# A change to a kernel

A Trainium2 kernel in raw Bass for eight cores. Each change is traced through the code before it is run; then its result is given, and at the end why.

## The inputs

From the reference program:

~~~python
kernel_name = 'mk_decoder_preln_d1_seqx_r8_67efe1'
~~~

The reference program's inputs, by name, type and shape, before any split over the cores:

~~~text
x: float32 [8, 256, 128]
ctx_1024: float32 [8, 256, 128]
mask_SxS2_ff0: float32 [256, 256]
L0_attn_qk_w: float32 [128, 256]
L0_attn_qk_b: float32 [256]
L0_attn_v_w: float32 [128, 128]
L0_attn_cproj_w: float32 [128, 128]
L0_attn_resid_gain: float32 [1, 16, 1, 1]
L0_attn_skip_gain: float32 [1, 16, 1, 1]
L0_attn_centre_gain: float32 [1, 16, 1, 1]
L0_xattn_qkv_base_w: float32 [384, 384]
L0_xattn_qkv_spline_w: float32 [384, 384, 8]
L0_xattn_qkv_scaler: float32 [384, 384]
L0_xattn_out_base_w: float32 [128, 128]
L0_xattn_out_spline_w: float32 [128, 128, 8]
L0_xattn_out_scaler: float32 [128, 128]
L0_ffn_w_gate: int32 [384, 128]
L0_ffn_w_up: int32 [384, 128]
L0_ffn_w_down: int32 [128, 384]
~~~

## The kernel

This version passes the check below. Parts that the changes do not touch are left out, as marked.

~~~python
from contextlib import ExitStack
import numpy as np
import concourse.bass as bass
from concourse import mybir
from concourse.alu_op_type import AluOpType as ALU
ACT = mybir.ActivationFunctionType
F32 = mybir.dt.float32
F32R = mybir.dt.float32r
BF16 = mybir.dt.bfloat16
I32 = mybir.dt.int32
AX = mybir.AxisListType
CORES, S, D, H = 8, 256, 128, 16
P = 128
NT = S // P
HD = D // H
HL = 4
HG = H // HL
FIRST_ADDED = 2
HALVES = 2
ROWS = P // HL
QROWS = 3 * HD
KROWS = QROWS + 2
NB = 8
KP = NB + 1
FT = 3
LEAST = -3.0e38
NEG = -1.0e30
EPS = 1e-5
H_GRID = 0.4
SCALE = 1.0 / float(np.sqrt(HD))
RSQRT_MAGIC = float(0x5F3759DF)
CUBIC = 3.0 / 8.0
RSQRT_SCALE = -0.5 * CUBIC**3
PLANE_ORDER = [k + n for k in range(NB // 2) for n in (0, NB // 2)]
POOL_PLANES = 4
def constants():
# ... lines 37 to 52 left out
    blocks = np.tile(np.repeat(np.eye(HG), P, axis=1), (2, 1))
# ... lines 54 to 69 left out
    def by_tile(a):
        a = np.tile(np.repeat(a, 2, axis=1).T, (H, 1)).reshape(P, NT, 1, P)
        return np.concatenate([a * SCALE, a], axis=2)
# ... lines 73 to 79 left out
COL, COLS, CAUSAL, SEL, ROPE, UNIFORM, BLOCKS = constants()
NCOL = COLS.shape[1]
class Event:
    def __init__(self, sem, per=1, unit=1):
        self.sem, self.per, self.unit = sem, per, unit
    def at(self, t, n=None):
        return (t * self.per + (self.per if n is None else n)) * self.unit
def build(nc, a, out):
    with ExitStack() as ctx:
        def sb(name, shape, dt=F32):
            return ctx.enter_context(nc.sbuf_tensor(name, shape, dt))
        def sem(name):
            return ctx.enter_context(nc.semaphore(name))
        def event(name, per=1, unit=1):
            return Event(sem(name), per, unit)
        def await_(eng, ev, t, n=None):
            eng.wait_ge(ev.sem, ev.at(t, n))
        banks = [ctx.enter_context(nc.psum_tensor(f"bank{n}", [P, 512], F32)) for n in range(8)]
        first = sb("first", [P, S + P + NCOL])
        x = first[:, 0:S].rearrange("p (t d) -> p t d", t=NT)
        ident = first[:, S:S + P]
        def col(name):
            c = S + P + COL[name]
            return first[:, c:c + 1]
        bias_in = sb("bias_in", [2 * HG, 2 * P + HG * P])
        bias, blocks = bias_in[:, 0:2 * P], bias_in[:, 2 * P:]
        w_stack = sb("w_stack", [P, 2, HG, P])
        attn_w = sb("attn_w", [P, 2 * D + 3 * H])
        vw, w_proj = attn_w[:, 0:D], attn_w[:, D:2 * D]
        gains = attn_w[:, 2 * D:].rearrange("p (n h) -> p n h", n=3)
        uniform = sb("uniform", [P, NT, S])
        causal_f = sb("causal_f", [P, 2, P])
        ctx_t = sb("ctx_t", [P, S])
        scaler = sb("scaler", [P, 3, 3 * D])
        base = sb("base", [P, 3, 3 * D])
        spl = sb("spl", [P, 3, NB, 3 * D])
        sel_f = sb("sel_f", [P, 4, P])
        rope_c = sb("rope_c", [P, P + 4 * S])
        rope_rot = rope_c[:, 0:P]
        cos, sin = (rope_c[:, P + n * 2 * S:P + (n + 1) * 2 * S].rearrange("p (t s q) -> p t (s q)", t=NT, s=2) for n in range(2))
        mask_q = sb("mask_q", [P, NT, S])
        mask_t = sb("mask_t", [P, NT, S])
        out_w = sb("out_w", [P, KP + 1, D])
        ffn_i = sb("ffn_i", [P, 3, FT * P], I32)
        ident_r = sb("ident_r", [P, P], F32R)
        ident_b = sb("ident_b", [P, P], BF16)
        causal_b = sb("causal_b", [P, 2, P], BF16)
        sel_r = sb("sel_r", [P, 4, HG, P], F32R)
        bias_hl = sb("bias_hl", [2 * HG, 2 * P], F32R)
        bias_low = sb("bias_low", [2 * HG, 2 * P])
        blocks_r = sb("blocks_r", [2 * HG, HG * P], F32R)
        wv2 = sb("wv2", [P, 2, D])
        wv_skip = sb("wv_skip", [P, D])
        def kan_w(n, c):
            return spl[:, n, c] if c < NB else base[:, n]
        kan_wo = sb("kan_wo", [P, KP, D])
        ffn_w = sb("ffn_w", [P, 3, FT * P])
        mask_k = sb("mask_k", [P, 2, NT, S], F32R)
        ld = {n: sem("ld_" + n) for n in ("first", "bias", "stack", "attn", "uniform", "causal", "ctx", "scaler", "base",
                                          "sel", "rope", "mask_q", "mask_t", "out", "ffn")}
        ld_spl = [[sem(f"ld_spl{r}_{c}") for c in range(2)] for r in range(3)]
        cast = sem("cast")
        bias_rounded = sem("bias_rounded")
        bias_lowered = sem("bias_lowered")
        bias_split = sem("bias_split")
        blocks_cast = sem("blocks_cast")
        small_w = sem("small_w")
        sel_ready = sem("sel_ready")
        mask_ready = sem("mask_ready")
        ctx_scaled = sem("ctx_scaled")
        ctx_v_scaled = sem("ctx_v_scaled")
        ctx_v_scaled_dve = sem("ctx_v_scaled_dve")
        base_summed = sem("base_summed")
        kan_w_ready = [sem(f"kan_w_ready{n}") for n in range(2)]
        out_w_ready = sem("out_w_ready")
        ffn_ready = sem("ffn_ready")
        ones_set = sem("ones_set")
        def keep_clock(pe, n, bank):
            for _ in range(n):
                nc.tensor.matmul(bank[:], ident_b[:], causal_b[:, 0].unsqueeze(1).broadcast_to([P, HG, P]),
                                 start=True, stop=True, skip_group_check=True)
        class Norm:
            def __init__(self, name, bank_of):
                self.bank_of = bank_of
                self.v = [sb(f"{name}_v{t}", [P, 15]) for t in range(NT)]
                self.xn = [sb(f"{name}_xn{t}", [P, D]) for t in range(NT)]
                self.xt = sb(f"{name}_xt", [P, NT, P])
                self.step = [sem(f"{name}_step{t}") for t in range(NT)]
                self.normed = event(name + "_normed")
                self.turned = event(name + "_turned")
                self.out = event(name + "_out")
            def dve(self, dve, tiles):
                def parts(t):
                    v = self.v[t]
                    return [v[:, 0:6], v[:, 6:8], v[:, 6:7], v[:, 7:8]] + [v[:, n:n + 1] for n in range(8, 15)]
                for t in tiles:
                    stats = parts(t)[0]
                    nc.vector.bn_stats(stats, x[:, t]).then_inc(self.step[t], 1)
                for t in tiles:
                    stats, mean_var = parts(t)[0:2]
                    dve.wait_ge(self.step[t], 1)
                    nc.vector.bn_aggr(mean_var, stats).then_inc(self.step[t], 1)
                for t in tiles:
                    _, _, mean, var, v_eps, r0, w, cubic, r1, prod, r2 = parts(t)
                    dve.wait_ge(self.step[t], 2)
                    nc.vector.tensor_scalar(v_eps, var, EPS, None, ALU.add).then_inc(self.step[t], 1)
                for t in tiles:
                    _, _, mean, var, v_eps, r0, w, cubic, r1, prod, r2 = parts(t)
                    dve.wait_ge(self.step[t], 3)
                    nc.vector.tensor_scalar(r0.bitcast(I32), v_eps.bitcast(I32), -0.5, RSQRT_MAGIC, ALU.mult, ALU.add).then_inc(self.step[t], 1)
                for t in tiles:
                    _, _, mean, var, v_eps, r0, w, cubic, r1, prod, r2 = parts(t)
                    dve.wait_ge(self.step[t], 4)
                    nc.vector.tensor_scalar(w, r0, v_eps, r0, ALU.mult, ALU.mult).then_inc(self.step[t], 1)
                for t in tiles:
                    _, _, mean, var, v_eps, r0, w, cubic, r1, prod, r2 = parts(t)
                    dve.wait_ge(self.step[t], 5)
                    nc.vector.tensor_scalar(cubic, w, 10.0 / 3.0, w, ALU.subtract, ALU.mult).then_inc(self.step[t], 1)
                for t in tiles:
                    _, _, mean, var, v_eps, r0, w, cubic, r1, prod, r2 = parts(t)
                    dve.wait_ge(self.step[t], 6)
                    nc.vector.tensor_scalar(r1, cubic, 5.0, r0, ALU.add, ALU.mult).then_inc(self.step[t], 1)
                for t in tiles:
                    _, _, mean, var, v_eps, r0, w, cubic, r1, prod, r2 = parts(t)
                    dve.wait_ge(self.step[t], 7)
                    nc.vector.tensor_scalar(prod, r1, v_eps, r1, ALU.mult, ALU.mult).then_inc(self.step[t], 1)
                for t in tiles:
                    _, _, mean, var, v_eps, r0, w, cubic, r1, prod, r2 = parts(t)
                    dve.wait_ge(self.step[t], 8)
                    nc.vector.tensor_scalar(r2, prod, 3.0 / CUBIC**2, r1, ALU.subtract, ALU.mult).then_inc(self.step[t], 1)
                for t in tiles:
                    _, _, mean, var, v_eps, r0, w, cubic, r1, prod, r2 = parts(t)
                    dve.wait_ge(self.step[t], 9)
                    nc.vector.tensor_scalar(self.xn[t][:], x[:, t], mean, r2, ALU.subtract, ALU.mult).then_inc(self.normed.sem, 1)
            def pe(self, pe, t):
                await_(pe, self.normed, t)
                nc.tensor.transpose(self.bank_of[t][:, 0:P], self.xn[t][:], ident).then_inc(self.turned.sem, 1)
            def act(self, act, t):
                await_(act, self.turned, t)
                nc.scalar.activation(self.xt[:, t], self.bank_of[t][:, 0:P], ACT.Copy, scale=RSQRT_SCALE).then_inc(self.out.sem, 1)
        probs = [sb(f"probs{n}", [P, NT * HG * P]) for n in range(2)]
        o_lane = [sb(f"o_lane{t}", [P, HL, P]) for t in range(NT)]
# ... lines 222 to 225 left out
        class Attention:
            def __init__(self, name, causal, score_banks, turn_bank, out_banks, flip_banks):
                self.causal = causal
                self.sign = 1.0 if causal else -1.0
                self.score_banks, self.turn_bank, self.out_banks, self.flip_banks = score_banks, turn_bank, out_banks, flip_banks
                self.q_stack = sb(name + "_q_stack", [P, NT, HG, P], F32R)
                self.k_stack = sb(name + "_k_stack", [P, NT, HG, P], F32R)
                self.v_aug = sb(name + "_v_aug", [P, NT, H, ROWS])
                self.row_max = [sb(f"{name}_row_max{t}", [P, H]) for t in range(NT)]
                self.max_hi, self.max_lo = max_hi, max_lo
                self.probs = probs
                self.o_lane, self.rsum, self.o_tok = o_lane, rsum, o_tok
                self.o_feat = sb(name + "_o_feat", [P, NT, P])
                self.q_ready = event(name + "_q_ready")
                self.k_ready = event(name + "_k_ready")
                self.v_ready = event(name + "_v_ready")
                self.parts = [len(self.max_parts(t, 0)) * HL for t in range(NT)]
                self.s_ready = [event(f"{name}_s_ready{t}") for t in range(NT)]
                self.s_max = [event(f"{name}_s_max{t}") for t in range(NT)]
                self.m_turned = event(name + "_m_turned", HALVES)
                self.m_hi = event(name + "_m_hi", HALVES)
                self.m_lo = event(name + "_m_lo", HALVES)
                self.m_placed = [event(f"{name}_m_placed{half}", 2, 16) for half in range(HALVES)]
                self.unmasked = event(name + "_unmasked")
                self.mask_added = event(name + "_mask_added")
                self.e_ready = event(name + "_e_ready", HL)
                self.e_done = event(name + "_e_done", HL)
                self.pv = event(name + "_pv", HL)
                self.pv_out = event(name + "_pv_out", HL)
                self.o_turned = event(name + "_o_turned")
                self.o_rsum = event(name + "_o_rsum")
                self.o_norm = event(name + "_o_norm")
                self.flipped = event(name + "_flipped")
                self.flipped_out = event(name + "_flipped_out")
            def keys(self, t):
                return t + 1 if self.causal else NT
            def max_parts(self, t, lane):
                blocks = min(HG, 512 // (P * self.keys(t)))
                parts = HG // blocks
                return [(lane * parts + n, n * blocks, blocks) for n in range(parts)]
            def pe_max(self, pe, t, lane, part=None, fill=0, bank=None):
                r, n_keys = lane * ROWS, self.keys(t) * P
                for n, g0, ng in self.max_parts(t, lane) if part is None else [self.max_parts(t, lane)[part]]:
                    o = banks[n % 2][:].rearrange("p (g k) -> p g k", g=ng)
                    if lane == 0:
                        await_(pe, self.q_ready, t if self.causal else n)
                        await_(pe, self.k_ready, self.keys(t) - 1 if self.causal else n)
                    if n >= 2:
                        pe.wait_ge(self.s_max[t].sem, n - 1)
                    elif t:
                        pe.wait_ge(self.s_max[t - 1].sem, self.parts[t - 1] - 1 + n)
                    if self.causal:
                        nc.tensor.matmul(o[:, :, n_keys - P:n_keys], ident_b[:], causal_b[:, 0].unsqueeze(1).broadcast_to([P, ng, P]),
                                         start=True, stop=False, skip_group_check=True)
                    for g in range(ng):
                        last = nc.tensor.matmul(o[:, g, :].rearrange("p (t k) -> p t k", k=P), self.q_stack[r:r + QROWS, t, g0 + g, :],
                                                self.k_stack[r:r + QROWS, 0:self.keys(t), g0 + g, :],
                                                start=(g == 0 and not self.causal), stop=(g == ng - 1), skip_group_check=True)
                    last.then_inc(self.s_ready[t].sem, 1)
                    keep_clock(pe, fill, bank)
            def dve_max(self, dve, t, lane, part=None):
                for n, g0, ng in self.max_parts(t, lane) if part is None else [self.max_parts(t, lane)[part]]:
# ... lines 288 to 290 left out
                    if self.causal:
                        nc.vector.tensor_reduce(self.row_max[t][:, h:h + ng], o, AX.X, ALU.max, negate=True).then_inc(self.s_max[t].sem, 1)
                    else:
                        for g in range(ng):
                            last = nc.vector.tensor_tensor_reduce(o[:, g, :], o[:, g, :], mask_q[:, t], 1.0, LEAST, ALU.add, ALU.max,
                                                                  self.row_max[t][:, h + g:h + g + 1])
                        last.then_inc(self.s_max[t].sem, 1)
            def turned(self, t, half):
                return self.turn_bank[t][0:H // HALVES, half * P:(half + 1) * P]
            def pe_turn_max(self, pe, t, half):
                if half:
                    await_(pe, self.m_lo, t, half)
                pe.wait_ge(self.s_max[t].sem, self.parts[t] // HALVES * (half + 1))
                heads = slice(half * H // HALVES, (half + 1) * H // HALVES)
                nc.tensor.transpose(self.turned(t, half), self.row_max[t][:, heads], ident).then_inc(self.m_turned.sem, 1)
            def act_split_max(self, act, t, half):
                await_(act, self.m_turned, t, half + 1)
                nc.scalar.activation(self.max_hi[t][half][:], self.turned(t, half), ACT.Copy, scale=self.sign).then_inc(self.m_hi.sem, 1)
            def dve_split_max(self, dve, t, half):
                await_(dve, self.m_hi, t, half + 1)
                nc.vector.scalar_tensor_tensor(out=self.max_lo[t][half][:], in0=self.turned(t, half), scalar=self.sign,
                                               in1=self.max_hi[t][half][:].bitcast(F32), op0=ALU.mult, op1=ALU.subtract).then_inc(self.m_lo.sem, 1)
            def sp_place_max(self, sp, t):
                lanes = P // HALVES
                for half in range(HALVES):
                    for row, src, made in ((QROWS, self.max_hi[t][half], self.m_hi), (QROWS + 1, self.max_lo[t][half], self.m_lo)):
                        await_(sp, made, t, half + 1)
                        sp.dma_start(self.q_stack[half * lanes + row:(half + 1) * lanes:ROWS, t, :, :].bitcast(F32),
                                     src[:].bitcast(F32)).then_inc(self.m_placed[half].sem, 16)
            def bank_of(self, t, lane, kt):
                if self.keys(t) == 1:
                    return self.score_banks[lane % 2]
                return self.score_banks[(lane % 2) * NT + kt]
            def probs_of(self, lane, kt):
                return self.probs[lane % 2][:, kt * HG * P:(kt + 1) * HG * P]
            def pe_masks(self, pe, t, lane, key_tiles=range(NT)):
                n = t * HL + lane
                free = n - 1 if lane >= 2 or not self.causal else t * HL
                if free >= 1:
                    pe.wait_ge(self.e_done.sem, free)
                if self.causal and t and lane == 1:
                    pe.wait_ge(self.s_max[t].sem, self.parts[t])
                for kt in key_tiles[:self.keys(t)]:
                    if self.added_by_dve(t, lane, kt):
                        continue
                    o = self.bank_of(t, lane, kt)[:].rearrange("p (g q) -> p g q", g=HG)
                    if not self.causal:
                        for half in range(2):
                            nc.tensor.matmul(o, ident_r[:], mask_k[:, half, kt, t * P:(t + 1) * P].unsqueeze(1).broadcast_to([P, HG, P]),
                                             start=(half == 0), stop=False, skip_group_check=True)
                    elif kt == t:
                        nc.tensor.matmul(o, ident_b[:], causal_b[:, 1].unsqueeze(1).broadcast_to([P, HG, P]),
                                         start=True, stop=False, skip_group_check=True)
            def added_by_dve(self, t, lane, kt):
                return not self.causal and kt == NT - 1 and t * HL + lane >= FIRST_ADDED
            def pe_scores(self, pe, t, lane):
                if lane % (HL // HALVES) == 0:
                    await_(pe, self.m_placed[lane // (HL // HALVES)], t)
                r = lane * ROWS
                for kt in reversed(range(self.keys(t))):
                    o = self.bank_of(t, lane, kt)[:].rearrange("p (g q) -> p g q", g=HG)
                    added = self.added_by_dve(t, lane, kt)
                    masked = not added and (not self.causal or kt == t)
                    for g in range(HG):
                        last = nc.tensor.matmul(o[:, g, :], self.k_stack[r:r + KROWS, kt, g, :], self.q_stack[r:r + KROWS, t, g, :],
                                                start=(g == 0 and not masked), stop=True, skip_group_check=True)
                    if added:
                        last.then_inc(self.unmasked.sem, 1)
                last.then_inc(self.e_ready.sem, 1)
            def dve_mask(self, dve, t, lane):
                n, kt = t * HL + lane - FIRST_ADDED, NT - 1
                await_(dve, self.unmasked, n)
                o = self.bank_of(t, lane, kt)[:].rearrange("p (g q) -> p g q", g=HG)
                nc.vector.tensor_tensor(o, o, mask_t[:, kt, t * P:(t + 1) * P].unsqueeze(1).broadcast_to([P, HG, P]), ALU.add).then_inc(self.mask_added.sem, 1)
            def act_exp(self, act, t, lane):
# ... lines 366 to 369 left out
                for kt in range(self.keys(t)):
                    if self.added_by_dve(t, lane, kt):
                        await_(act, self.mask_added, n - FIRST_ADDED)
                    last = nc.scalar.activation(self.probs_of(lane, kt), self.bank_of(t, lane, kt)[:], ACT.Exp)
                last.then_inc(self.e_done.sem, 1)
            def pe_values(self, pe, t, lane):
                n = t * HL + lane
                if lane == 0:
                    await_(pe, self.v_ready, self.keys(t) - 1)
                await_(pe, self.e_done, t, lane + 1)
                if n:
                    pe.wait_ge(self.pv_out.sem, n)
                for kt in range(self.keys(t)):
                    for g in range(HG):
                        last = nc.tensor.matmul(banks[6][g * ROWS:(g + 1) * ROWS, 0:P], self.v_aug[:, kt, g * HL + lane, :],
                                                self.probs_of(lane, kt).rearrange("p (g q) -> p g q", g=HG)[:, g, :],
                                                start=(kt == 0), stop=(kt == self.keys(t) - 1), tile_position=(0, g * ROWS),
                                                skip_group_check=True)
                last.then_inc(self.pv.sem, 1)
            def act_values(self, act, t, lane):
                await_(act, self.pv, t, lane + 1)
                nc.scalar.activation(self.o_lane[t][:, lane, :], banks[6][:, 0:P], ACT.Copy).then_inc(self.pv_out.sem, 1)
            def pe_turn_out(self, pe, t):
                await_(pe, self.pv_out, t)
                for lane in range(HL):
                    last = nc.tensor.transpose(self.out_banks[t][:, lane * P:(lane + 1) * P], self.o_lane[t][:, lane, :], ident)
                last.then_inc(self.o_turned.sem, 1)
            def dve_divide(self, dve, t):
# ... lines 398 to 404 left out
            def pe_flip(self, pe, t):
                await_(pe, self.o_norm, t)
                nc.tensor.transpose(self.flip_banks[t][:, 0:P], self.o_tok[t][:], ident).then_inc(self.flipped.sem, 1)
            def act_flip_out(self, act, t):
                await_(act, self.flipped, t)
                nc.scalar.activation(self.o_feat[:, t], self.flip_banks[t][:, 0:P], ACT.Copy).then_inc(self.flipped_out.sem, 1)
        class Splines:
            GROUPS = 2
            IN = 4 // GROUPS
            def __init__(self, name, source, ready, temps=None, planes=None):
                self.source, self.ready_in = source, ready
                self.temps = temps or [[[sb(f"{name}_{n}{t}_{i}", [P, self.IN, P]) for i in range(self.GROUPS)] for t in range(NT)]
                                       for n in ("u", "near", "far", "near2", "far2")]
                self.planes = planes or [sb(f"{name}_planes{t}", [P, KP, P]) for t in range(NT)]
                self.u, self.near, self.far, self.near2, self.far2 = self.temps
                self.folded = event(name + "_folded", self.GROUPS)
                self.distance = event(name + "_distance", self.GROUPS)
                self.clipped = event(name + "_clipped", self.GROUPS)
                self.squared = event(name + "_squared", 2 * self.GROUPS)
                self.cubed = event(name + "_cubed", self.GROUPS)
                self.basis = event(name + "_basis", self.GROUPS)
                self.tanh_out = event(name + "_tanh_out")
                self.silu = event(name + "_silu")
                self.masked = event(name + "_masked", NB)
                self.order = PLANE_ORDER + [NB]
            def act_tanh(self, act, t):
                act.wait_ge(*self.ready_in(t))
                nc.scalar.activation(self.planes[t][:, NB], self.source(t), ACT.Tanh, scale=0.5).then_inc(self.tanh_out.sem, 1)
# ... lines 433 to 438 left out
            def act_distance(self, act, t, i):
                u = self.u[t][i]
                await_(act, self.folded, t, i + 1)
                nc.scalar.activation(u[:], u[:], ACT.Abs, bias=col("minus2")).then_inc(self.distance.sem, 1)
# ... lines 443 to 447 left out
            def act_square(self, act, t, i):
                await_(act, self.clipped, t, i + 1)
                for src, dst in ((self.far, self.far2), (self.near, self.near2)):
                    nc.scalar.activation(dst[t][i][:], src[t][i][:], ACT.Square).then_inc(self.squared.sem, 1)
# ... lines 452 to 487 left out
            def dve_first(self, dve, t):
                self.dve_clip(dve, t, 0)
                self.dve_cubes(dve, t, 0)
# ... lines 491 to 498 left out
        norm3 = Norm("norm3", [banks[7], banks[5]])
        self_att = Attention("self", True, [*banks[2:4], *banks[0:2]], [banks[4], banks[5]], [banks[7], banks[0]], [banks[7], banks[0]])
        cross = Attention("cross", False, banks[2:6], [banks[6], banks[7]], [banks[7], banks[2]], [banks[7], banks[3]])
        ctx_kan = Splines("ctx_kan", lambda t: ctx_t[:, t * P:(t + 1) * P], lambda t: (ld["ctx"], 16))
        x_kan = Splines("x_kan", lambda t: norm2.xt[:, t], lambda t: (norm2.out.sem, t + 1), temps=ctx_kan.temps)
# ... lines 504 to 535 left out
        def shares_bank(t):
            return t == 0
        rot_bank = [banks[7], banks[7]]
        cross_stack_bank = [[banks[1], banks[3]], [banks[0], banks[2]]]
        def half_blocks(half):
            return slice(half * HG // 2, (half + 1) * HG // 2)
        def by_block(bank):
            return bank[:].rearrange("p (g t q) -> p t g q", g=HG // 2, t=NT)
        out_done = event("out_done")
        x3_added = event("x3_added")
# ... lines 546 to 556 left out
        with nc.Block() as block:
# ... lines 558 to 565 left out
                def load_splines(r, c):
                    sp.dma_start(spl[:, r, c * 4:c * 4 + 4].rearrange("p c o -> p (c o)"), a["spline"][:, r, c]).then_inc(ld_spl[r][c], 16)
# ... lines 568 to 590 left out
            def _(pool):
# ... lines 592 to 596 left out
                nc.gpsimd.tensor_tensor(bias_hl[:], bias_low[:], bias_hl[:].bitcast(F32), ALU.add).then_inc(bias_split, 1)
                nc.gpsimd.tensor_copy(ident_b[:], ident)
                nc.gpsimd.tensor_copy(ident_r[:], ident)
                for att in (self_att, cross):
                    nc.gpsimd.memset(att.v_aug[:], 0.0).then_inc(ones_set, 1)
# ... lines 602 to 606 left out
                def scale(r, c, dst, done):
                    pool.wait_ge(ld_spl[r][c // 4], 16)
                    nc.gpsimd.tensor_tensor(dst, spl[:, r, c], scaler[:, r], ALU.mult).then_inc(done, 1)
# ... lines 610 to 646 left out
            def _(act):
# ... lines 648 to 661 left out
                def extra_to_sbuf(t):
                    await_(act, extra, t)
                    nc.scalar.activation(extra_t[:, t], extra_bank[t][:, 0:P], ACT.Copy).then_inc(extra_out.sem, 1)
# ... lines 665 to 669 left out
                def v_to_sbuf(t):
                    await_(act, kan_v_done, t)
                    nc.scalar.activation(cross.v_aug[:, t, :, 0:HD], kan_v[t].rearrange("p (h d) -> p h d", d=HD), ACT.Copy).then_inc(cross.v_ready.sem, 1)
                def high(t):
                    await_(act, roped, t)
                    nc.scalar.activation(qk_hi[:, t], qk[:, t], ACT.Copy).then_inc(hi_done.sem, 1)
                def q_stack_out(half):
                    await_(act, stacked, half, 2)
                    nc.scalar.activation(cross.q_stack[:, :, half_blocks(half), :], by_block(cross_stack_bank[0][half]), ACT.Copy).then_inc(cross.q_ready.sem, 1)
                def bring_silu():
                    nc.scalar.activation(silu_table[:], col("minus2"), ACT.Silu)
                def gate(t):
                    await_(act, gate_done, t)
                    nc.scalar.activation(h[t].rearrange("p f q -> p (f q)"), gate_bank[t][:, 0:FT * P], ACT.Silu).then_inc(silu_done.sem, 1)
# ... lines 684 to 783 left out
                for t in range(NT):
                    gate(t)
            @block.tensor
            def _(pe):
                def project(t):
                    pe.wait_ge(ld["stack"], 16)
                    await_(pe, norm1.out, t)
                    for s in range(2):
                        for g in range(HG):
                            nc.tensor.matmul(stack_bank[s][t][:, g * P:(g + 1) * P], w_stack[:, s, g, :], norm1.xt[:, t],
                                             start=(g == 0), stop=False, skip_group_check=True)
                        pe.wait_ge(bias_split, 1)
                        pe.wait_ge(blocks_cast, 1)
                        nc.tensor.matmul(stack_bank[s][t][:], bias_hl[:, s * P:(s + 1) * P], blocks_r[:],
                                         start=False, stop=True, skip_group_check=True).then_inc(projected.sem, 1)
                def values(t):
                    pe.wait_ge(small_w, 1)
                    nc.tensor.matmul(v_bank[t][:, 0:2 * D], norm1.xt[:, t], wv2[:].rearrange("p n d -> p (n d)"), start=True, stop=True).then_inc(v_done.sem, 1)
                def extras(t):
                    pe.wait_ge(ld["uniform"], 16)
                    await_(pe, centre_out, t)
                    await_(pe, self_att.v_ready, t)
                    nc.tensor.matmul(extra_bank[t][:, 0:P], wv_skip[:], norm1.xt[:, t], start=True, stop=False)
                    for kt in range(t + 1):
                        last = nc.tensor.matmul(extra_bank[t][:, 0:P], v_centre[:, kt, :], uniform[:, kt, t * P:(t + 1) * P],
                                                start=False, stop=(kt == t))
                    last.then_inc(extra.sem, 1)
                def project_out(t):
                    await_(pe, extra_out, t)
                    await_(pe, self_att.flipped_out, t)
                    nc.tensor.matmul(proj_bank[t][:, 0:D], extra_t[:, t], w_proj, start=True, stop=False)
                    nc.tensor.matmul(proj_bank[t][:, 0:D], self_att.o_feat[:, t], w_proj, start=False, stop=True).then_inc(self_proj.sem, 1)
                def kan(source, w, t, steps, qk=True, v=True):
                    o = kan_bank[t]
                    for i in steps:
# ... lines 819 to 823 left out
                        if qk:
                            for n in range(2):
                                last = nc.tensor.matmul(o[:, n * P:(n + 1) * P], kan_w(w, c)[:, n * D:(n + 1) * D], source.planes[t][:, c],
                                                        start=(begin and n == 0), stop=False, skip_group_check=True)
                            if end:
                                last.then_inc(kan_done.sem, 1)
                        if v:
                            last = nc.tensor.matmul(kan_v[t], source.planes[t][:, c], kan_w(w, c)[:, 2 * D:3 * D],
                                                    start=(begin and not shares_bank(t)), stop=False, skip_group_check=True)
                            if end:
                                last.then_inc(kan_v_done.sem, 1)
                def ctx_products(t, steps, **parts):
                    if t == 0 and steps[0] == 0:
                        await_(pe, self_att.k_ready, NT - 1)
                        await_(pe, extra_out, NT - 1)
                    kan(ctx_kan, 1, t, steps, **parts)
                def x_products(t, steps, **parts):
                    kan(x_kan, 0, t, steps, **parts)
                def rotate(t):
                    pe.wait_ge(ld["rope"], 16)
                    await_(pe, kan_out, t)
                    if t:
                        await_(pe, sin_done, t - 1)
                    nc.tensor.matmul(rot_bank[t][:, 0:2 * P], rope_rot, qk[:, t], start=True, stop=True).then_inc(rotated.sem, 1)
                def stack(half):
                    pe.wait_ge(sel_ready, 1 + HG)
                    await_(pe, hi_done, NT - 1)
                    await_(pe, lo_done, NT - 1)
                    for s in (1, 0):
                        for n, g in enumerate(range(HG)[half_blocks(half)]):
                            o = cross_stack_bank[s][half][:, n * S:(n + 1) * S].rearrange("p (t q) -> p t q", t=NT)
                            nc.tensor.matmul(o, sel_r[:, 2 * s, g, :], qk_hi[:, :, s * P:(s + 1) * P], start=True, stop=False)
                            last = nc.tensor.matmul(o, sel_r[:, 2 * s + 1, g, :], qk_lo[:, :, s * P:(s + 1) * P], start=False, stop=True)
                        last.then_inc(stacked.sem, 1)
                def output(t, steps):
                    pe.wait_ge(out_w_ready, NB + 1)
                    for i in steps:
                        c = out_kan.order[i]
                        out_kan.pe_wait(pe, t, i)
                        last = nc.tensor.matmul(out_bank[t][:, 0:D], out_kan.planes[t][:, c], kan_wo[:, c, :],
                                                start=(i == 0), stop=(i == KP - 1), skip_group_check=True)
                        if i == KP - 1:
                            last.then_inc(out_done.sem, 1)
                def widen(n, t):
                    pe.wait_ge(ffn_ready, 1)
                    await_(pe, norm3.out, t)
                    bank, done = ((gate_bank[t], gate_done), (up_bank[t], up_done))[n]
                    for f in range(FT):
                        last = nc.tensor.matmul(bank[:, f * P:(f + 1) * P], ffn_w[:, n, f * P:(f + 1) * P], norm3.xt[:, t],
                                                start=True, stop=True)
                    last.then_inc(done.sem, 1)
                def down(t):
                    await_(pe, h_done, t)
                    for f in range(FT):
                        last = nc.tensor.matmul(down_bank[t][:, 0:D], h[t][:, f, :], ffn_w[:, 2, f * P:(f + 1) * P],
                                                start=(f == 0), stop=(f == FT - 1))
                    last.then_inc(down_done.sem, 1)
                pe.wait_ge(ld["first"], 16)
                for _ in range(6):
                    nc.tensor.matmul(banks[0][:, 0:P], ident, ident, start=True, stop=True)
                for t in range(NT):
                    norm1.pe(pe, t)
                nc.tensor.matmul(banks[0][:, 0:P], ident, ident, start=True, stop=True)
                for t in range(NT):
                    project(t)
                pe.wait_ge(cast, 1)
                self_att.pe_max(pe, 0, 0)
                for t in range(NT):
                    values(t)
                for lane in range(1, 3):
                    self_att.pe_max(pe, 0, lane, fill=1, bank=banks[2])
                self_att.pe_turn_max(pe, 0, 0)
                self_att.pe_max(pe, 0, 3, fill=1, bank=banks[2])
                self_att.pe_max(pe, 1, 0, 0, fill=1, bank=banks[2])
                self_att.pe_turn_max(pe, 0, 1)
                self_att.pe_max(pe, 1, 0, 1, fill=1, bank=banks[2])
                self_att.pe_max(pe, 1, 1, 0, fill=1, bank=banks[2])
                self_att.pe_masks(pe, 0, 0)
                self_att.pe_masks(pe, 0, 1)
                self_att.pe_max(pe, 1, 1, 1)
                self_att.pe_scores(pe, 0, 0)
                self_att.pe_max(pe, 1, 2, 0)
                self_att.pe_scores(pe, 0, 1)
                self_att.pe_turn_max(pe, 1, 0)
                self_att.pe_max(pe, 1, 2, 1)
                await_(pe, centre_out, 0)
                self_att.pe_values(pe, 0, 0)
                self_att.pe_max(pe, 1, 3, 0)
                self_att.pe_masks(pe, 0, 2)
                self_att.pe_scores(pe, 0, 2)
                self_att.pe_max(pe, 1, 3, 1)
                self_att.pe_values(pe, 0, 1)
                self_att.pe_masks(pe, 0, 3)
                self_att.pe_scores(pe, 0, 3)
                await_(pe, centre_out, 1)
                await_(pe, self_att.v_ready, 1)
                extras(0)
                await_(pe, self_att.m_lo, 0)
                extras(1)
                self_att.pe_turn_max(pe, 1, 1)
                self_att.pe_values(pe, 0, 2)
                ctx_products(0, range(0, 2))
                self_att.pe_values(pe, 0, 3)
                ctx_products(0, range(2, 4))
                await_(pe, self_att.m_lo, 1)
                self_att.pe_turn_out(pe, 0)
                self_att.pe_masks(pe, 1, 0)
                self_att.pe_masks(pe, 1, 1)
                self_att.pe_scores(pe, 1, 0)
                self_att.pe_scores(pe, 1, 1)
                ctx_products(0, range(4, 5))
                self_att.pe_flip(pe, 0)
                self_att.pe_values(pe, 1, 0)
                project_out(0)
                self_att.pe_masks(pe, 1, 2)
                self_att.pe_scores(pe, 1, 2)
                ctx_products(0, range(5, 6))
                self_att.pe_values(pe, 1, 1)
                self_att.pe_masks(pe, 1, 3)
                self_att.pe_scores(pe, 1, 3)
                await_(pe, x2_added, 0)
                norm2.pe(pe, 0)
                ctx_products(0, range(6, 7))
                self_att.pe_values(pe, 1, 2)
                ctx_products(0, range(7, 8))
                self_att.pe_values(pe, 1, 3)
                ctx_products(0, range(8, 9))
                self_att.pe_turn_out(pe, 1)
                ctx_products(1, range(0, 1))
                self_att.pe_flip(pe, 1)
                ctx_products(1, range(1, 2))
                project_out(1)
                ctx_products(1, range(2, 5))
                ctx_products(1, range(5, 8), v=False)
                await_(pe, x2_added, 1)
                norm2.pe(pe, 1)
                ctx_products(1, range(8, 9), v=False)
                x_products(0, range(0, 9))
                x_products(1, range(0, 3), v=False)
                rotate(0)
                x_products(1, range(3, 9), v=False)
                ctx_products(1, range(5, 7), qk=False)
                rotate(1)
                ctx_products(1, range(7, 9), qk=False)
                x_products(1, range(0, 9), qk=False)
                keep_clock(pe, 2, banks[0])
                for half in range(2):
                    stack(half)
                pe.wait_ge(ld["mask_q"], 16)
                pe.wait_ge(mask_ready, 2)
                await_(pe, cos_done, NT - 1)
                cross.pe_max(pe, 0, 0, 0)
                cross.pe_masks(pe, 0, 1, [0])
                cross.pe_max(pe, 0, 0, 1)
                cross.pe_masks(pe, 0, 1, [1])
                for part in range(2):
                    cross.pe_max(pe, 0, 1, part)
                    cross.pe_masks(pe, 0, 0, [part])
                await_(pe, cross.v_ready, NT - 1)
                cross.pe_max(pe, 0, 2, 0, fill=2, bank=banks[7])
                cross.pe_turn_max(pe, 0, 0)
                cross.pe_max(pe, 0, 2, 1, fill=2, bank=banks[7])
                cross.pe_max(pe, 0, 3, fill=2, bank=banks[7])
                cross.pe_max(pe, 1, 0, 0, fill=2, bank=banks[7])
                cross.pe_turn_max(pe, 0, 1)
                cross.pe_max(pe, 1, 0, 1, fill=2, bank=banks[7])
                cross.pe_scores(pe, 0, 0)
                cross.pe_max(pe, 1, 1, 0)
                keep_clock(pe, 1, banks[7])
                cross.pe_scores(pe, 0, 1)
                cross.pe_max(pe, 1, 1, 1)
                keep_clock(pe, 1, banks[7])
                await_(pe, cross.m_lo, 0)
                cross.pe_values(pe, 0, 0)
                cross.pe_max(pe, 1, 2, 0)
                keep_clock(pe, 1, banks[7])
                cross.pe_masks(pe, 0, 2)
                cross.pe_scores(pe, 0, 2)
                cross.pe_turn_max(pe, 1, 0)
                cross.pe_max(pe, 1, 2, 1)
                cross.pe_values(pe, 0, 1)
                cross.pe_max(pe, 1, 3, 0)
                cross.pe_masks(pe, 0, 3)
                cross.pe_scores(pe, 0, 3)
                cross.pe_max(pe, 1, 3, 1)
                cross.pe_values(pe, 0, 2)
                cross.pe_masks(pe, 1, 0)
                cross.pe_turn_max(pe, 1, 1)
                cross.pe_scores(pe, 1, 0)
                cross.pe_values(pe, 0, 3)
                cross.pe_masks(pe, 1, 1)
                cross.pe_scores(pe, 1, 1)
                await_(pe, cross.m_lo, 1)
                cross.pe_turn_out(pe, 0)
                cross.pe_values(pe, 1, 0)
                cross.pe_masks(pe, 1, 2)
                cross.pe_scores(pe, 1, 2)
                cross.pe_flip(pe, 0)
                cross.pe_values(pe, 1, 1)
                cross.pe_masks(pe, 1, 3)
                cross.pe_scores(pe, 1, 3)
                keep_clock(pe, 2, banks[0])
                cross.pe_values(pe, 1, 2)
                keep_clock(pe, 2, banks[0])
                cross.pe_values(pe, 1, 3)
                keep_clock(pe, 1, banks[0])
                cross.pe_turn_out(pe, 1)
                output(0, range(0, 2))
                keep_clock(pe, 2, banks[0])
                cross.pe_flip(pe, 1)
                for i in range(2, KP):
                    output(0, range(i, i + 1))
                    keep_clock(pe, 1, banks[0])
                keep_clock(pe, 6, banks[0])
                for i in range(KP):
                    output(1, range(i, i + 1))
                    if i < KP // 2:
                        keep_clock(pe, 1, banks[6])
                keep_clock(pe, 12, banks[6])
                for t in range(NT):
                    await_(pe, x3_added, t)
                    norm3.pe(pe, t)
                keep_clock(pe, 2, banks[6])
                for n in range(2):
                    for t in range(NT):
                        widen(n, t)
                for t in range(NT):
                    down(t)
            @block.vector
            def _(dve):
                def value_weights():
                    dve.wait_ge(ld["attn"], 16)
                    for n, dst in ((0, wv2[:, 0]), (1, wv2[:, 1]), (2, wv_skip[:])):
                        last = nc.vector.tensor_tensor(dst.rearrange("p (h d) -> p h d", d=HD), vw.rearrange("p (h d) -> p h d", d=HD),
                                                       gains[:, n, :].unsqueeze(2).broadcast_to([P, H, HD]), ALU.mult)
                    last.then_inc(small_w, 1)
# ... lines 1060 to 1067 left out
                def centre(t):
                    await_(dve, self_att.v_ready, t)
                    nc.vector.tensor_copy(v_centre[:, t], v_bank[t][:, D:2 * D]).then_inc(centre_out.sem, 1)
                def residual(t, done, bank, added):
                    await_(dve, done, t)
                    nc.vector.tensor_tensor(x[:, t], x[:, t], bank[:, 0:D], ALU.add).then_inc(added.sem, 1)
                    await_(dve, added, t)
                def ctx_weights(c):
                    dve.wait_ge(ld["scaler"], 16)
                    dve.wait_ge(ld_spl[2][c // 4], 16)
                    nc.vector.tensor_tensor(spl[:, 2, c], spl[:, 2, c], scaler[:, 2], ALU.mult).then_inc(ctx_v_scaled_dve, 1)
                def rope(t):
                    dve.wait_ge(ld["rope"], 16)
                    await_(dve, kan_out, t)
                    if shares_bank(t):
                        await_(dve, cross.v_ready, t)
                    nc.vector.tensor_tensor(qk_cos[:, t], kan_bank[t][:, 0:2 * P], cos[:, t], ALU.mult).then_inc(cos_done.sem, 1)
                    await_(dve, rotated, t)
                    nc.vector.tensor_tensor(qk[:, t], rot_bank[t][:, 0:2 * P], sin[:, t], ALU.mult).then_inc(sin_done.sem, 1)
                    await_(dve, cos_done, t)
                    await_(dve, sin_done, t)
                    nc.vector.tensor_tensor(qk[:, t], qk[:, t], qk_cos[:, t], ALU.add).then_inc(roped.sem, 1)
                def low(t):
                    await_(dve, hi_done, t)
                    nc.vector.tensor_tensor(qk_lo[:, t], qk[:, t], qk_hi[:, t].bitcast(F32), ALU.subtract).then_inc(lo_done.sem, 1)
                def k_stack_out(half):
                    await_(dve, stacked, half, 1)
                    nc.vector.tensor_scalar(cross.k_stack[:, :, half_blocks(half), :], by_block(cross_stack_bank[1][half]), col("max_rows"), None,
                                            ALU.add).then_inc(cross.k_ready.sem, 1)
                def gated(t):
                    await_(dve, silu_done, t)
                    await_(dve, up_done, t)
                    nc.vector.tensor_tensor(h[t].rearrange("p f q -> p (f q)"), h[t].rearrange("p f q -> p (f q)"), up_bank[t][:, 0:FT * P],
                                            ALU.mult).then_inc(h_done.sem, 1)
                dve.wait_ge(ld["first"], 16)
                norm1.dve(dve, range(NT))
                value_weights()
                ctx_kan.dve_clip(dve, 0, 0)
                ctx_kan.dve_clip(dve, 0, 1)
                for s in range(2):
                    stack_out(s, 0)
                stack_out(0, 1)
                self_att.dve_max(dve, 0, 0)
                stack_out(1, 1)
                for lane in range(1, 3):
                    self_att.dve_max(dve, 0, lane)
                self_att.dve_split_max(dve, 0, 0)
                self_att.dve_max(dve, 0, 3)
                self_att.dve_max(dve, 1, 0, 0)
                self_att.dve_split_max(dve, 0, 1)
                self_att.dve_max(dve, 1, 0, 1)
                self_att.dve_max(dve, 1, 1)
                for t in range(NT):
                    centre(t)
                self_att.dve_max(dve, 1, 2)
                self_att.dve_max(dve, 1, 3, 0)
                self_att.dve_split_max(dve, 1, 0)
                self_att.dve_max(dve, 1, 3, 1)
                ctx_kan.dve_cubes(dve, 0, 0)
                ctx_kan.dve_basis(dve, 0, 0)
                ctx_kan.dve_clip(dve, 1, 0)
                self_att.dve_split_max(dve, 1, 1)
                ctx_kan.dve_clip(dve, 1, 1)
                for c in PLANE_ORDER[POOL_PLANES:]:
                    ctx_weights(c)
                ctx_kan.dve_cubes(dve, 0, 1)
# ... lines 1134 to 1207 left out
def laid_out(inputs, core):
    i = {n: np.asarray(v) for n, v in inputs.items()}
    def heads(w):
        return w.reshape(H, 3, HD, *w.shape[1:]).swapaxes(0, 1).reshape(w.shape)
# ... lines 1212 to 1218 left out
    def tiles(m):
        return m.reshape(NT, P, -1).transpose(1, 0, 2).reshape(P, -1)
    def pieces(w):
        w = np.moveaxis(w, 0, -1)
        return np.moveaxis(w.reshape(-1, P, *w.shape[1:]), 0, 1)
    x = i["x"][core]
    gains = [np.tile(i[f"L0_attn_{n}_gain"].reshape(1, H), (P, 1)) for n in ("resid", "centre", "skip")]
# ... lines 1226 to 1230 left out
    arrays = {
        "first": np.concatenate([tiles(x), np.eye(P, dtype=np.float32), COLS], axis=1),
        "bias": np.concatenate([np.tile(stacked(i["L0_attn_qk_b"], True).reshape(2, HG, P).swapaxes(0, 1).reshape(HG, 2 * P), (2, 1)), BLOCKS], axis=1),
        "w_stack": stacked(i["L0_attn_qk_w"], False),
        "attn_w": np.concatenate([i["L0_attn_v_w"], i["L0_attn_cproj_w"], *gains], axis=1),
        "uniform": UNIFORM, "causal": CAUSAL.reshape(P, -1), "ctx_t": i["ctx_1024"][core].T, "sel": SEL, "rope": ROPE,
# ... lines 1237 to 1244 left out
def kernel(**inputs):
    import concourse.bacc as bacc
    from concourse.bass_utils import run_bass_kernel_spmd
    arrays = [laid_out(inputs, core) for core in range(CORES)]
    nc = bacc.Bacc("TRN2", target_bir_lowering=False, num_devices=1)
    aps = {n: nc.dram_tensor(f"in_{n}", v.shape, mybir.dt.from_np(v.dtype), kind="ExternalInput").ap() for n, v in arrays[0].items()}
    out = nc.dram_tensor("out_tokens", (NT, P, D), F32, kind="ExternalOutput").ap()
# ... lines 1252 to 1255 left out
~~~

## The check

Each version is built for the chip and then run in the instruction-level simulator with its race detector on. The run must end, and the outputs must be finite and agree with the reference within bounds. A version can fail by a data race, a semaphore race, a deadlock, NaN or inf, wrong values, a read of memory that it has not written, or a refusal by the build. The simulator fills memory that was never written with NaN and refuses most reads of bytes that still belong to an earlier tile.

## Change 1, to the kernel above

~~~diff
--- before.py
+++ after.py
@@ -121,6 +121,7 @@
         mask_t = sb("mask_t", [P, NT, S])
         out_w = sb("out_w", [P, KP + 1, D])
         ffn_i = sb("ffn_i", [P, 3, FT * P], I32)
+        idle_in = sb("idle_in", [P, 512], BF16)
         ident_r = sb("ident_r", [P, P], F32R)
         ident_b = sb("ident_b", [P, P], BF16)
         causal_b = sb("causal_b", [P, 2, P], BF16)
@@ -138,6 +139,7 @@
         ld = {n: sem("ld_" + n) for n in ("first", "bias", "stack", "attn", "uniform", "causal", "ctx", "scaler", "base",
                                           "sel", "rope", "mask_q", "mask_t", "out", "ffn")}
         ld_spl = [[sem(f"ld_spl{r}_{c}") for c in range(2)] for r in range(3)]
+        idle_set = sem("idle_set")
         cast = sem("cast")
         bias_rounded = sem("bias_rounded")
         bias_lowered = sem("bias_lowered")
@@ -158,6 +160,12 @@
             for _ in range(n):
                 nc.tensor.matmul(bank[:], ident_b[:], causal_b[:, 0].unsqueeze(1).broadcast_to([P, HG, P]),
                                  start=True, stop=True, skip_group_check=True)
+        def warm_up(pe, n, bank):
+            for _ in range(n):
+                nc.tensor.matmul(bank[:], idle_in[:, 0:P], idle_in[:], start=True, stop=True, skip_group_check=True)
+        def keep_clock_beside(pe, n, bank, first_col):
+            for _ in range(n):
+                nc.tensor.matmul(bank[:, first_col:512], idle_in[:, 0:P], idle_in[:, first_col:512], start=False, stop=True, skip_group_check=True)
         class Norm:
             def __init__(self, name, bank_of):
                 self.bank_of = bank_of
@@ -878,14 +886,15 @@
                         last = nc.tensor.matmul(down_bank[t][:, 0:D], h[t][:, f, :], ffn_w[:, 2, f * P:(f + 1) * P],
                                                 start=(f == 0), stop=(f == FT - 1))
                     last.then_inc(down_done.sem, 1)
+                pe.wait_ge(idle_set, 1)
+                warm_up(pe, 17, banks[0])
                 pe.wait_ge(ld["first"], 16)
-                for _ in range(6):
-                    nc.tensor.matmul(banks[0][:, 0:P], ident, ident, start=True, stop=True)
                 for t in range(NT):
                     norm1.pe(pe, t)
-                nc.tensor.matmul(banks[0][:, 0:P], ident, ident, start=True, stop=True)
+                warm_up(pe, 2, banks[0])
                 for t in range(NT):
                     project(t)
+                    warm_up(pe, 1, banks[0])
                 pe.wait_ge(cast, 1)
                 self_att.pe_max(pe, 0, 0)
                 for t in range(NT):
@@ -941,6 +950,7 @@
                 self_att.pe_values(pe, 1, 1)
                 self_att.pe_masks(pe, 1, 3)
                 self_att.pe_scores(pe, 1, 3)
+                keep_clock_beside(pe, 24, banks[5], 2 * P)
                 await_(pe, x2_added, 0)
                 norm2.pe(pe, 0)
                 ctx_products(0, range(6, 7))
@@ -1002,29 +1012,38 @@
                 cross.pe_turn_max(pe, 1, 0)
                 cross.pe_max(pe, 1, 2, 1)
                 cross.pe_values(pe, 0, 1)
+                keep_clock(pe, 1, banks[7])
                 cross.pe_max(pe, 1, 3, 0)
+                keep_clock(pe, 1, banks[7])
                 cross.pe_masks(pe, 0, 3)
                 cross.pe_scores(pe, 0, 3)
                 cross.pe_max(pe, 1, 3, 1)
+                keep_clock(pe, 1, banks[7])
                 cross.pe_values(pe, 0, 2)
+                keep_clock(pe, 1, banks[0])
                 cross.pe_masks(pe, 1, 0)
                 cross.pe_turn_max(pe, 1, 1)
                 cross.pe_scores(pe, 1, 0)
                 cross.pe_values(pe, 0, 3)
+                keep_clock(pe, 2, banks[0])
                 cross.pe_masks(pe, 1, 1)
                 cross.pe_scores(pe, 1, 1)
+                keep_clock(pe, 2, banks[0])
                 await_(pe, cross.m_lo, 1)
                 cross.pe_turn_out(pe, 0)
                 cross.pe_values(pe, 1, 0)
+                keep_clock(pe, 2, banks[0])
                 cross.pe_masks(pe, 1, 2)
                 cross.pe_scores(pe, 1, 2)
+                keep_clock(pe, 2, banks[0])
                 cross.pe_flip(pe, 0)
                 cross.pe_values(pe, 1, 1)
+                keep_clock(pe, 2, banks[0])
                 cross.pe_masks(pe, 1, 3)
                 cross.pe_scores(pe, 1, 3)
-                keep_clock(pe, 2, banks[0])
+                keep_clock(pe, 3, banks[0])
                 cross.pe_values(pe, 1, 2)
-                keep_clock(pe, 2, banks[0])
+                keep_clock(pe, 3, banks[0])
                 cross.pe_values(pe, 1, 3)
                 keep_clock(pe, 1, banks[0])
                 cross.pe_turn_out(pe, 1)
@@ -1099,6 +1118,7 @@
                     await_(dve, up_done, t)
                     nc.vector.tensor_tensor(h[t].rearrange("p f q -> p (f q)"), h[t].rearrange("p f q -> p (f q)"), up_bank[t][:, 0:FT * P],
                                             ALU.mult).then_inc(h_done.sem, 1)
+                nc.vector.memset(idle_in[:], 0.0).then_inc(idle_set, 1)
                 dve.wait_ge(ld["first"], 16)
                 norm1.dve(dve, range(NT))
                 value_weights()
~~~

### Trace

1. The diff, hunk by hunk.
 - `idle_in` [128, 512] BF16: 1,024 bytes per partition of SBUF.
 - `idle_set`: a new semaphore.
 - `warm_up`: bf16 matmuls, `start=True`, over 512 columns of a bank. `keep_clock_beside`: `start=False`, over columns `first_col:512`.
 - PE start: 17 warm-ups replace six `ident` matmuls, two replace one, and one is added after each `project(t)`. All target `banks[0]`.
 - After `self_att.pe_scores(pe, 1, 3)`: 24 matmuls into `banks[5]`, columns 256:512.
 - Cross attention: `keep_clock` in `banks[7]` after `pe_values(0, 1)`, `pe_max(1, 3, 0)` and `pe_max(1, 3, 1)`; then in `banks[0]` at several places, and two existing counts go from 2 to 3.
 - DVE: `nc.vector.memset(idle_in[:], 0.0).then_inc(idle_set, 1)` comes first on the queue.

2. Space. The growth is 1 KiB. Lines 504 to 535 and others hold allocations that are not printed, so the total cannot be formed.

3. `idle_in` and `idle_set`. Is the buffer written before its first read? The memset covers all 512 columns and raises `idle_set` to 1. PE has `pe.wait_ge(idle_set, 1)` before the first warm-up, and every later reader follows on the same PE queue. DVE waits for nothing before the memset, so no cycle arises. Stationary [128, 128] and moving [128, 512] are both bf16 in SBUF, with 512 fp32 columns of output in one bank, which is legal. Zero operands give finite zeros.

4. Warm-ups around norm1 and `project`. The old code already wrote `banks[0]` without a wait, both before and after `norm1.pe`; the wider write meets the same bank on the same engine. The new placement after `project(0)` needs `banks[0]` to lie outside `stack_bank`, whose definition is left out. For t=1, `pe_max(0, 0)` writes `banks[0]` after waiting only for the t=0 stacks, so a t=1 stack there would already be destroyed. For t=0 the printed lines do not decide. This stays open.

5. After the second warm-up, `pe_max(pe, 0, 0)` starts its own group in `banks[0]` with `start=True` on the causal mask. The first write clears the bank's bits, so the warm-up zeros leave no trace. Matmuls complete in program order, as the Trainium skill's TensorE page states.

6. `keep_clock_beside(pe, 24, banks[5], 2 * P)`. Could it damage values? Its product is zero: it adds zero where the bit is set and writes zero where it is clear, and `start=False` clears no bits in columns 0:256. The Trainium skill's PSUM page, however, counts a PE write and a DVE read of one bank and quadrant as a collision even at disjoint columns. PE has `await_(pe, self_att.m_lo, 1)` earlier, so the turned-max reads of `banks[5]` are over. Whether `proj_bank[0]` is `banks[5]`, with `residual` reading it during these 24 matmuls, depends on unprinted lines. It remains possible, not shown.

7. Cross attention, first new `keep_clock(pe, 1, banks[7])`. What does bank 7 hold there? `cross` is built with turn banks `[banks[6], banks[7]]`, so `turned(1, 0)` is `banks[7][0:8, 0:128]`. PE order is:
 - `cross.pe_turn_max(pe, 1, 0)`: writes those bytes and raises `m_turned` to 3.
 - `cross.pe_max(pe, 1, 2, 1)`
 - `cross.pe_values(pe, 0, 1)`
 - `keep_clock(pe, 1, banks[7])`: `start=True`, all 128 partitions, columns 0:512.

 The readers are `act_split_max(1, 0)`, which waits for `m_turned` ≥ 3, and `dve_split_max(1, 0)`, which waits for `m_hi` ≥ 3 and raises `m_lo` to 3.

8. Does any PE wait between the transpose and the overwrite cover `m_lo` ≥ 3? For cross, `keys` = 2, so `blocks` = min(4, 512 // 256) = 2. There are 2 parts per lane, and `parts[1]` = 8.
 - `pe_turn_max(1, 0)` itself waited for `s_max[1]` ≥ 4.
 - `pe_max(1, 2, 1)` has n = 5 and waits for `s_max[1]` ≥ 4, already met. It writes `banks[1]`.
 - `pe_values(0, 1)` waits for `e_done` ≥ 2 and `pv_out` ≥ 1. Both are ACT increments, for exp of lane 1 and the copy of lane 0. `added_by_dve(0, 1, 1)` is false because 1 < `FIRST_ADDED`, so that exp needs no mask addition from DVE.

 None of these names `m_hi` or `m_lo`. The first that does is `await_(pe, self.m_lo, t, half)` in `pe_turn_max(1, 1)`, which waits for 1*2+1 = 3, and it comes after all three new bank-7 matmuls.

9. Could ACT's queue order close it? The body of `act_exp` and the order of ACT's calls are partly left out. Even if ACT ran its split before exp of lane 1, that would cover only ACT's read. DVE's read begins after `m_hi` and reads the same bank 7 bytes; no printed wait of PE follows it. The scores for lane 1 were issued before the transpose, so that exp need not await this split either.

10. The second and third bank-7 matmuls are little better. `pe_max(1, 3, 0)` has n = 6 and waits for `s_max[1]` ≥ 5; `pe_max(1, 3, 1)` waits for ≥ 6. Whether DVE issues its split before those reductions is in unprinted lines. The first matmul fails without them.

11. How did the existing bank-7 fills stay clear? The last, `keep_clock(pe, 1, banks[7])` after `pe_max(1, 2, 0)`, is before `pe_turn_max(1, 0)`. At that point bank 7 holds nothing of the turned maxima. The new lines cross exactly that boundary.

12. First `banks[0]` fill, after `pe_values(0, 2)`. `pe_max(1, 3, 0)` with n = 6 left scores in `banks[0]`, which DVE reads and rewrites through `tensor_tensor_reduce` before `s_max[1]` reaches 7. PE has waited for only 6. `e_done` ≥ 3 brings in `mask_added` for lane 2, whose DVE position is unprinted. This is a second possible overlap. Later ones follow `pe_turn_max(1, 1)`, which waits for 8.

13. Weighing. The `idle_in` handshake and the early order hold as printed; the stack and projection banks stay open. The fault shown by printed lines is the full-bank overwrite of `banks[7]` with DVE's read of `turned(1, 0)` unordered against it. Depending on timing the maximum may also be replaced, giving wrong row maxima, but the unordered access and bank conflict are met before any output comparison. The expected failure is a data race in PSUM bank 7.

Verdict before the run: it fails with a data race (chance of passing: 4 in 100).

### Result

The version failed with a data race.

~~~text
PsumBankConflict: PSUM bank conflict (core 0): PE WRITE(bank7) and the earlier Activation READ(bank7) both use PSUM bank 7, partitions 0-31, and nothing orders them: the earlier instruction is Activation instruction #101 and engine PE is only synchronized with Activation instructions through #100.
Prior Instruction I-410 : ACT Activation wait:S[cross_m_turned]>=3 out=[dt.float32r@max_hi1_0_set:[[128, 8], [1, 128]]] in=[dt.float32@bank7_set:[[512, 8], [1, 128]], 0, -1, 0] func=ActivationFunctionType.Copy  update:S[cross_m_hi]++1
Current Instruction I-1219 :  PE Matmult out=[dt.float32@bank7_set:[[512, 128], [1, 512]]] in=[dt.bfloat16@causal_b_set:[[256, 128], [0, 4], [1, 128]], dt.bfloat16@ident_b_set:[[128, 128], [1, 128]]] start_tensor_calc=True stop_tensor_calc=True tile_size=(128, 128) tile_position=(0, 0) 
~~~

## Trying a fix

Steps 7 and 8 found this: Activation I-410 (#101, waiting for cross_m_turned ≥ 3) reads bank 7, while PE I-1219, likely the first new fill, knows Activation only through #100. The three fills, and step 12's bank 0 fill, need banks that PE's own waits have freed.

~~~diff
--- before.py
+++ after.py
@@ -1013,13 +1013,14 @@
                 cross.pe_max(pe, 1, 2, 1)
                 cross.pe_values(pe, 0, 1)
-                keep_clock(pe, 1, banks[7])
+                keep_clock(pe, 1, banks[4])
                 cross.pe_max(pe, 1, 3, 0)
-                keep_clock(pe, 1, banks[7])
+                keep_clock(pe, 1, banks[4])
                 cross.pe_masks(pe, 0, 3)
                 cross.pe_scores(pe, 0, 3)
                 cross.pe_max(pe, 1, 3, 1)
-                keep_clock(pe, 1, banks[7])
+                pe.wait_ge(cross.pv_out.sem, 2)
+                keep_clock(pe, 1, banks[6])
                 cross.pe_values(pe, 0, 2)
-                keep_clock(pe, 1, banks[0])
+                keep_clock(pe, 1, banks[2])
                 cross.pe_masks(pe, 1, 0)
                 cross.pe_turn_max(pe, 1, 1)
~~~

`e_done` ≥ 2 frees bank 4 until `pe_masks(0, 3)` restarts it, `pv_out` ≥ 2 frees bank 6, and `e_done` ≥ 3 frees bank 2 until `pe_masks(1, 0)`. The added wait only repeats the one `pe_values(0, 2)` makes next, so no deadlock should arise. Later bank 0 fills follow `s_max[1]` ≥ 8. The risk is a hidden fault in unprinted bank assignments, such as `out_bank`, but the run likely passed the earlier fills already. Chance of passing: 87 in 100.

The patched version passed the check.

The run confirms that the patched order satisfies the detector; the patched version was not run on a chip. It cures the bank 7 fault and keeps every added fill. The bank 6 fill now stands behind the wait for `pv_out` ≥ 2. Of the four fills that were moved, the printed lines show only the first unsafe. Whether the other three were unsafe rests on DVE's left-out order, and no run tested them alone.

## Why change 1 failed

The Trainium skill's PSUM page gives the deciding rule: accesses of two engines to one bank and quadrant need an order. Before the change, PE's next bank 7 write after that transpose was `pe_turn_max(1, 1)`, itself behind `m_lo` ≥ 3. A chip would be exposed too: by that page a collision ends with status 1004 and mostly gives the readers wrong data, and even without overlap in time the fill can replace the maxima.

The trace in hindsight. The forecast was right, and steps 7 and 8 decided it. The message names the ACT read, which step 9 left open, and not the DVE read, which the trace weighted more.

Step 4 rested on `stack_bank`, step 6 on `proj_bank`, and step 9 on `act_exp` and ACT's order, all left out. The result settles that ACT's split for t=1, half 0 is not ordered before the bank 7 fill. The patched version keeps the early warm-ups and the bank 5 fill, so the check accepts both. It moves step 12's fill from `banks[0]` to `banks[2]`; whether the old place races was not run.

To carry over. When a filler matmul is added that writes any part of a PSUM bank, list the ACT and DVE reads and writes of the same bank and quadrants, at whatever columns. Check that each is ordered against the filler: the earlier ones by a wait on PE, direct or through another engine, and the later ones by their own waits. Where the filler overwrites data, check also that its last reader is done.
